# A change to a kernel

A Trainium2 kernel in Tile for eight cores. Each change is traced through the code before it is run; then its result is given, and at the end why.

## The inputs

From the reference program:

~~~python
kernel_name = 'mk_prb_d2_jaxref_r4_c83c49'
~~~

The reference program's inputs, by name, type and shape, before any split over the cores:

~~~text
L0_attn_x: bfloat16 [4, 2048, 256]
L0_attn_Wa: bfloat16 [256, 256]
L0_attn_Wx: bfloat16 [256, 256]
L0_attn_ba: bfloat16 [256]
L0_attn_bx: bfloat16 [256]
L0_attn_Lam: bfloat16 [256]
L0_ffn_Wq: bfloat16 [256, 1024]
L0_ffn_bq: bfloat16 [1024]
L0_ffn_Wk: bfloat16 [256, 1024]
L0_ffn_bk: bfloat16 [1024]
L0_ffn_Wv: bfloat16 [256, 1024]
L0_ffn_bv: bfloat16 [1024]
L0_ffn_Wr: bfloat16 [256, 16]
L0_ffn_br: bfloat16 [16]
L0_ffn_Wo: bfloat16 [256, 256]
L0_ffn_bo: bfloat16 [256]
L1_attn_W_q: bfloat16 [256, 256]
L1_attn_b_q: bfloat16 [256]
L1_attn_W_k: bfloat16 [256, 256]
L1_attn_b_k: bfloat16 [256]
L1_attn_W_v: bfloat16 [256, 256]
L1_attn_b_v: bfloat16 [256]
L1_attn_W_o: bfloat16 [256, 256]
L1_attn_b_o: bfloat16 [256]
L1_ffn_W_r: bfloat16 [256, 256]
L1_ffn_W_k: bfloat16 [256, 256]
L1_ffn_W_v: bfloat16 [256, 256]
L1_ffn_mu_r: bfloat16 [256]
L1_ffn_mu_k: bfloat16 [256]
~~~

## The kernel

This version passes the check below.

~~~python
import math
import numpy as np
from concourse import bass, mybir
from concourse.masks import make_identity
F32 = mybir.dt.float32
BF = mybir.dt.bfloat16
I32 = mybir.dt.int32
U32 = mybir.dt.uint32
AF = mybir.ActivationFunctionType
OP = mybir.AluOpType
ds = bass.ds
LN8 = math.log(8.0)
def input_shard_spec():
    return {
        "L0_attn_x": (("core_a", "core_b"), None, None),
        "L0_attn_Wa": (None, "hbm"),
        "L0_attn_Wx": (None, "hbm"),
        "L0_attn_ba": ("hbm",),
        "L0_attn_bx": ("hbm",),
        "L0_attn_Lam": ("hbm",),
    }
def kernel(tc, ins, outs):
    nc = tc.nc
    out = outs[0]
    ins = {k: v[tuple(slice(None) for _ in v.shape)] for k, v in ins.items()}
    V, S, G, PE = nc.vector, nc.scalar, nc.gpsimd, nc.tensor
    pid = nc.partition_id()
    par = pid % 2
    b2 = (pid // 2) * 2
    partner = b2 + (1 - par)
    mask_np = np.zeros((2, 128, 64), np.float32)
    jj_, cc_ = np.meshgrid(np.arange(64), np.arange(64), indexing="ij")
    for p_ in range(2):
        mask_np[p_, :64] = jj_ <= cc_
        mask_np[p_, 64:] = (jj_ <= cc_) if p_ == 1 else (jj_ < cc_)
    me_np = np.zeros((128, 2), np.float32)
    for e_ in range(2):
        me_np[:, e_] = np.where((np.arange(128) // 16) % 2 == e_, 0.25, 0.0)
    mask_d = nc.inline_tensor(mask_np)
    me_d = nc.inline_tensor(me_np)
    from contextlib import ExitStack
    with ExitStack() as es:
        cp = es.enter_context(tc.sbuf_pool(name="const", bufs=1))
        ap_ = es.enter_context(tc.sbuf_pool(name="act", bufs=1))
        wp = es.enter_context(tc.sbuf_pool(name="work", bufs=2))
        pp = es.enter_context(tc.psum_pool(name="ps", bufs=1))
        s_es = ExitStack()
        es.callback(s_es.close)
        s_pool = [s_es.enter_context(tc.psum_pool(name="psS0", bufs=3))]
        def psS():
            return s_pool[0].tile([128, 2, 512], F32, name="S", tag="S", bufs=3)
        def psS1():
            return s_pool[0].tile([128, 3, 512], F32, name="S1", tag="S1", bufs=2)
        def switch_spool():
            s_es.close()
            s_pool[0] = s_es.enter_context(tc.psum_pool(name="psS1", bufs=2, reuse_waits="tile"))
        def psA():
            return pp.tile([128, 512], F32, name="acc", tag="acc", bufs=1)
        def psM(shape=(128, 512), dt=F32):
            return pp.tile(list(shape), dt, name="m", tag="m", bufs=1)
        ET = mybir.EngineType
        ms = ExitStack()
        es.callback(ms.close)
        ms.enter_context(tc.manual_schedule(engines={ET.PE, ET.Activation, ET.DVE}))
        PB = 7
        identf = cp.tile([128, 128], F32, name="identf")
        make_identity(nc, identf[:])
        ident = cp.tile([128, 128], BF, name="ident")
        V.tensor_copy(ident[:], identf[:])
        epad = cp.tile([128, 384], BF, name="epad")
        G.memset(epad[:], 0.0)
        G.tensor_copy(epad[:, 128:256], identf[:])
        ones = cp.tile([128, 128], BF, name="ones")
        G.memset(ones[:], 1.0)
        onesf = cp.tile([128, 128], F32, name="onesf")
        G.memset(onesf[:], 1.0)
        quarter = cp.tile([128, 1], F32, name="quarter")
        G.memset(quarter[:], 0.25)
        wz = wp.tile([128, 512], BF, name="wz", tag="ts3", bufs=1)
        G.memset(wz[:], 0.0)
        warm = psS()
        for i in range(30):
            PE.matmul(warm[:, i % 2, :], lhsT=wz[:, 0:128], rhs=wz[:], start=True, stop=True)
        eps = cp.tile([128, 1], F32, name="eps")
        G.memset(eps[:], 1e-5)
        dum = cp.tile([128, 1], F32, name="dum")
        S.activation(dum[:], eps[:], AF.Sqrt)
        hl8 = cp.tile([128, 1], F32, name="hl8")
        G.memset(hl8[:], -0.5 * LN8)
        x_all = ap_.tile([128, 2, 8, 256], BF, name="x_all")
        xv = ins["L0_attn_x"].flatten().rearrange("(n p two c) -> p two n c", n=8, p=128, two=2, c=256)
        for n in range(0, 8, 2):
            nc.sync.dma_start(out=x_all[:, 0, n:n + 2, :], in_=xv[:, 0, n:n + 2, :])
            S.dma_start(out=x_all[:, 1, n:n + 2, :], in_=xv[:, 1, n:n + 2, :])
        def load(eng, name, shape, src, dt=BF):
            t = cp.tile(shape, dt, name="c_" + name)
            eng.dma_start(out=t[:], in_=src)
            return t
        k2 = lambda a: a.rearrange("(k p) n -> p k n", p=128)
        row = lambda a: a.rearrange("(o n) -> o n", o=1)
        col2 = lambda a: a.rearrange("(k p) -> p k", p=128)
        Wa = load(nc.sync, "Wa", [128, 2, 128], k2(ins["L0_attn_Wa"][:, :]))
        Wx = load(nc.sync, "Wx", [128, 2, 128], k2(ins["L0_attn_Wx"][:, :]))
        rgc = cp.tile([128, 3], BF, name="rgc")
        for i, n in enumerate(["L0_attn_ba", "L0_attn_bx", "L0_attn_Lam"]):
            nc.sync.dma_start(out=rgc[:, i:i + 1], in_=ins[n].rearrange("(p o) -> p o", o=1))
        Wr = load(nc.sync, "Wr", [128, 2, 16], k2(ins["L0_ffn_Wr"][:, :]))
        br = load(nc.sync, "br", [1, 16], row(ins["L0_ffn_br"]))
        Wqkv = ap_.tile([128, 3, 2, 1024], BF, name="Wqkv", tag="ev")
        Wq = Wqkv[:, 0]
        nc.sync.dma_start(out=Wq, in_=k2(ins["L0_ffn_Wq"][:, :]))
        Wk = Wqkv[:, 1]
        nc.sync.dma_start(out=Wk, in_=k2(ins["L0_ffn_Wk"][:, :]))
        Wv = Wqkv[:, 2]
        nc.sync.dma_start(out=Wv, in_=k2(ins["L0_ffn_Wv"][:, :]))
        b3 = ap_.tile([1, 3, 1024], BF, name="b3", tag="t6")
        for i, n in enumerate(["L0_ffn_bq", "L0_ffn_bk", "L0_ffn_bv"]):
            nc.sync.dma_start(out=b3[:, i, :], in_=row(ins[n]))
        Wo = load(nc.sync, "Wo", [128, 2, 256], k2(ins["L0_ffn_Wo"][:, :]))
        bo = load(nc.sync, "bo", [1, 256], row(ins["L0_ffn_bo"]))
        W1q = load(nc.sync, "W1q", [128, 2, 256], k2(ins["L1_attn_W_q"][:, :]))
        W1k = load(nc.sync, "W1k", [128, 2, 256], k2(ins["L1_attn_W_k"][:, :]))
        W1v = load(nc.sync, "W1v", [128, 2, 256], k2(ins["L1_attn_W_v"][:, :]))
        W1o = load(nc.sync, "W1o", [128, 2, 256], k2(ins["L1_attn_W_o"][:, :]))
        Fr = load(nc.sync, "Fr", [128, 2, 256], k2(ins["L1_ffn_W_r"][:, :]))
        Fk = load(nc.sync, "Fk", [128, 2, 256], k2(ins["L1_ffn_W_k"][:, :]))
        Fv = load(nc.sync, "Fv", [128, 2, 256], k2(ins["L1_ffn_W_v"][:, :]))
        c1b = cp.tile([128, 5, 2], BF, name="c1b")
        for i, n in enumerate(["L1_attn_b_q", "L1_attn_b_k", "L1_attn_b_v", "L1_ffn_mu_r", "L1_ffn_mu_k"]):
            nc.sync.dma_start(out=c1b[:, i, :], in_=col2(ins[n]))
        b1o = load(nc.sync, "b1o", [1, 256], row(ins["L1_attn_b_o"]))
        maskb = load(G, "maskb", [128, 64], mask_d[ds(par, 1), :, :].rearrange("o p c -> p (o c)"))
        me = load(G, "me", [128, 2], me_d[:, :], F32)
        def newton_rstd(var, n):
            v = wp.tile([128, n], F32, name="nr_v", tag="nr_v%d" % n)
            V.tensor_scalar(v[:], var, 1e-5, None, OP.add)
            ti = wp.tile([128, n], I32, name="nr_t", tag="nr_t%d" % n)
            V.tensor_scalar(ti[:], v[:].bitcast(I32), 1, None, OP.logical_shift_right)
            y = wp.tile([128, n], F32, name="nr_y", tag="nr_y%d" % n)
            V.tensor_scalar(y[:].bitcast(I32), ti[:], -1.0, 1597463007.0, OP.mult, OP.add)
            V.tensor_scalar(v[:], v[:], -0.5, None, OP.mult)
            a = wp.tile([128, n], F32, name="nr_a", tag="nr_a%d" % n)
            for _ in range(3):
                V.tensor_tensor(a[:], y[:], y[:], OP.mult)
                V.tensor_tensor(a[:], a[:], v[:], OP.mult)
                V.scalar_tensor_tensor(y[:], a[:], 1.5, y[:], OP.add, OP.mult)
            return y
        ab = cp.tile([128, 3], F32, name="ab")
        am = cp.tile([128, 1], F32, name="am")
        wrf = cp.tile([128, 2, 16], F32, name="wrf")
        G.tensor_copy(wrf[:], Wr[:])
        G.tensor_scalar(ab[:], rgc[:], 0.5, None, OP.mult)
        xnT = ap_.tile([128, 2, 2, 1024], BF, name="xnT", tag="t_xnT")
        xn = ap_.tile([128, 2, 8, 256], BF, name="xn", tag="t_xn")
        mv = cp.tile([128, 2, 8, 2], F32, name="mv")
        ssq = cp.tile([128, 5, 2], F32, name="ssq")
        junk = wp.tile([128, 256], BF, name="junk", tag="ts2")
        on_act = [(0, 1), (1, 1), (0, 3), (1, 3), (0, 5)]
        for a, (t, n) in enumerate(on_act):
            S.activation(junk[:], x_all[:, t, n, :], AF.Square, accum_out=ssq[:, a, 1:2])
            S.activation(junk[:], x_all[:, t, n, :], AF.Identity, accum_out=ssq[:, a, 0:1])
        for n in range(8):
            for t in range(2):
                if (t, n) not in on_act:
                    st = wp.tile([128, 6], F32, name="bn", tag="bn", bufs=4)
                    V.bn_stats(st[:], x_all[:, t, n, :])
                    V.bn_aggr(mv[:, t, n, :], st[:])
        V.tensor_scalar(ssq[:], ssq[:], 1.0 / 256, None, OP.mult)
        m2 = cp.tile([128, 5], F32, name="m2")
        V.tensor_tensor(m2[:], ssq[:, :, 0], ssq[:, :, 0], OP.mult)
        V.tensor_tensor(ssq[:, :, 1], ssq[:, :, 1], m2[:], OP.subtract)
        V.tensor_scalar(ssq[:, :, 1], ssq[:, :, 1], 0.0, None, OP.max)
        V.tensor_copy(mv[:, :, 1:5:2, :], ssq[:, 0:4, :].rearrange("p (n t) s -> p t n s", t=2))
        V.tensor_copy(mv[:, 0, 5, :], ssq[:, 4, :])
        sd = cp.tile([128, 16], F32, name="sd")
        S.activation(sd[:].rearrange("p (t n) -> p t n", t=2), mv[:, :, :, 1], AF.Sqrt, bias=eps[:])
        rs = cp.tile([128, 16], F32, name="rs")
        V.reciprocal(rs[:], sd[:])
        nmr = cp.tile([128, 16], F32, name="nmr")
        V.scalar_tensor_tensor(nmr[:].rearrange("p (t n) -> p t n", t=2), mv[:, :, :, 0], -1.0,
                               rs[:].rearrange("p (t n) -> p t n", t=2), OP.mult, OP.mult)
        xm_ps = psA()
        cnt = 0
        for t in range(2):
            for n0 in (0, 4):
                for n in range(n0, n0 + 4):
                    j = t * 8 + n
                    if n in (1, 4, 6):
                        S.activation(xn[:, t, n, :], x_all[:, t, n, :], AF.Identity, bias=nmr[:, j:j + 1],
                                     scale=rs[:, j:j + 1])
                    else:
                        V.tensor_scalar(xn[:, t, n, :], x_all[:, t, n, :], mv[:, t, n, 0:1], rs[:, j:j + 1],
                                        OP.subtract, OP.mult)
        S.activation(am[:], ab[:, 2:3], AF.Tanh)
        for t in range(2):
            for n0 in (0, 4):
                tp = s_pool[0].tile([128, 2, 4, 128], BF, name="tpS", tag="S", bufs=3)
                for n in range(4):
                    for k in range(2):
                        PE.transpose(tp[:, k, n, :], xn[:, t, n0 + n, k * 128:(k + 1) * 128], ident[:])
                        PE.matmul(xm_ps[:, k:k + 1], lhsT=xn[:, t, n0 + n, k * 128:(k + 1) * 128],
                                  rhs=ones[:, 0:1], start=(cnt == 0 and k == 0), stop=(cnt == 15),
                                  skip_group_check=True)
                    cnt += 1
                dst = xnT[:, :, t, n0 * 128:(n0 + 4) * 128].rearrange("p k (n c) -> p k n c", n=4)
                if n0 == 0:
                    S.copy(dst, tp[:])
                else:
                    V.tensor_copy(dst, tp[:])
        tha = ap_.tile([128, 2, 1024], F32, name="tha", tag="b8a")
        thu = ap_.tile([128, 2, 2, 1024], BF, name="thu", tag="b8d")
        sqbt = ap_.tile([128, 2, 2048], BF, name="sqbt", tag="b8e")
        thx, u = thu[:, 0], thu[:, 1]
        sq, bt = sqbt[:, 0, :], sqbt[:, 1, :]
        atat = ap_.tile([128, 2, 2048], F32, name="atat", tag="b16")
        at, at2 = atat[:, 0, :], atat[:, 1, :]
        def gate(W, o, bi, t):
            ps = psS()
            for h in range(2):
                for k in range(2):
                    PE.matmul(ps[:, h, :], lhsT=W[:, k, :], rhs=xnT[:, k, t, h * 512:(h + 1) * 512],
                              start=(k == 0), stop=(k == 1))
            S.activation(o[:, t, :], ps[:].rearrange("p a b -> p (a b)"), AF.Tanh, bias=ab[:, bi:bi + 1], scale=0.5)
        G.tensor_scalar(am[:], am[:], 0.5, 0.5, OP.mult, OP.add)
        G.tensor_scalar(am[:], am[:], 1.0, None, OP.min)
        xm = cp.tile([128, 2], F32, name="xm")
        V.tensor_copy(xm[:], xm_ps[:, 0:2])
        lg_ps = psM()
        for k in range(2):
            PE.matmul(lg_ps[0:1, 0:16], lhsT=xm[:, k:k + 1], rhs=wrf[:, k, :], start=(k == 0), stop=(k == 1))
        rt = cp.tile([1, 64], F32, name="rt")
        lg = rt[:, 0:16]
        V.scalar_tensor_tensor(lg, lg_ps[0:1, 0:16], 1.0 / 2048, br[:], OP.mult, OP.add)
        l8 = rt[:, 16:24]
        V.max(l8, lg)
        idx = cp.tile([1, 8], U32, name="idx")
        V.max_index(idx[:], l8, lg)
        V.tensor_scalar(rt[:, 24:25], l8[:, 0:1], -1.0, None, OP.mult)
        e16 = cp.tile([1, 16], F32, name="e16")
        S.activation(e16[:], lg, AF.Exp, bias=rt[:, 24:25], accum_out=rt[:, 25:26])
        S.activation(rt[:, 28:32], l8[:, 0:4], AF.Exp, bias=rt[:, 24:25])
        hs = [nc.values_load(idx[0:1, j:j + 1], min_val=0, max_val=15) for j in range(4)]
        Wqs = cp.tile([128, 2, 4, 64], BF, name="Wqs")
        Wks = cp.tile([128, 2, 4, 64], BF, name="Wks")
        Wvs = cp.tile([128, 2, 4, 64], BF, name="Wvs")
        bsr = cp.tile([1, 3, 4, 64], BF, name="bsr")
        for j in range(2):
            V.tensor_copy(Wqs[:, :, j, :], Wq[:, :, ds(hs[j] * 64, 64)])
            V.tensor_copy(Wks[:, :, j, :], Wk[:, :, ds(hs[j] * 64, 64)])
        for j in range(4):
            G.tensor_copy(bsr[:, :, j, :], b3[:, :, ds(hs[j] * 64, 64)])
        V.reciprocal(rt[:, 26:27], rt[:, 25:26])
        V.tensor_scalar(rt[:, 27:28], rt[:, 26:27], -1.0, None, OP.mult)
        S.activation(rt[:, 36:40], rt[:, 28:32], AF.Exp, scale=rt[:, 26:27], bias=rt[:, 27:28],
                     accum_out=rt[:, 33:34])
        S.activation(rt[:, 34:35], rt[:, 27:28], AF.Exp)
        V.scalar_tensor_tensor(rt[:, 35:36], rt[:, 34:35], 12.0, rt[:, 33:34], OP.mult, OP.add)
        V.reciprocal(rt[:, 32:33], rt[:, 35:36])
        g = rt[:, 40:44]
        V.tensor_scalar(g, rt[:, 36:40], rt[:, 32:33], None, OP.mult)
        gate(Wa, tha, 0, 0)
        gate(Wa, tha, 0, 1)
        gate(Wx, thx, 1, 0)
        for j in range(2, 4):
            V.tensor_copy(Wqs[:, :, j, :], Wq[:, :, ds(hs[j] * 64, 64)])
            V.tensor_copy(Wks[:, :, j, :], Wk[:, :, ds(hs[j] * 64, 64)])
        g_ps = psM()
        for i in range(3):
            for pr in range(2):
                PE.matmul(g_ps[:, 6 + i * 2 + pr:7 + i * 2 + pr],
                          lhsT=bsr[0:1, i, 2 * pr:2 * pr + 2, :].rearrange("p a b -> p (a b)"),
                          rhs=ones[0:1, 0:1], start=True, stop=True, skip_group_check=True)
        PE.matmul(g_ps[:, 0:4], lhsT=onesf[0:1, 0:128], rhs=g, start=True, stop=True, skip_group_check=True)
        PE.matmul(g_ps[0:64, 4:6], lhsT=onesf[0:1, 0:64], rhs=rt[:, 40:44:2], start=True, stop=True,
                  skip_group_check=True, tile_position=(0, 0))
        PE.matmul(g_ps[64:128, 4:6], lhsT=onesf[0:1, 0:64], rhs=rt[:, 41:44:2], start=True, stop=True,
                  skip_group_check=True, tile_position=(0, 64))
        gb = cp.tile([128, 12], F32, name="gb")
        V.tensor_copy(gb[:], g_ps[:, 0:12])
        gall = gb[:, 0:6]
        bsel = gb[:, 6:12].rearrange("p (a b) -> p a b", a=3)
        g2 = cp.tile([128, 2], F32, name="g2")
        V.scalar_tensor_tensor(g2[:], gall[:, 4:6], 0.125, gall[:, 4:6], OP.mult, OP.mult)
        for j in range(4):
            V.tensor_scalar(Wvs[:, :, j, :], Wv[:, :, ds(hs[j] * 64, 64)], gall[:, j:j + 1], None, OP.mult)
        QT = ap_.tile([128, 2, 1024], BF, name="QT")
        KT = ap_.tile([128, 2, 2048], BF, name="KT")
        V0 = ap_.tile([128, 16, 256], BF, name="V0")
        def projQ(pr, hlist=(0, 1)):
            for h in hlist:
                ps = psM()
                for k in range(2):
                    PE.matmul(ps[:], lhsT=Wqs[:, k, 2 * pr:2 * pr + 2, :].rearrange("p a b -> p (a b)"),
                              rhs=xnT[:, k, ds(par, 1), h * 512:(h + 1) * 512], start=(k == 0), stop=(k == 1))
                V.tensor_scalar(QT[:, pr, h * 512:(h + 1) * 512], ps[:], bsel[:, 0, pr:pr + 1], g2[:, pr:pr + 1],
                                OP.add, OP.mult)
        def projK(pr, q, ps=None):
            ps = psM() if ps is None else ps
            for k in range(2):
                PE.matmul(ps[:], lhsT=Wks[:, k, 2 * pr:2 * pr + 2, :].rearrange("p a b -> p (a b)"),
                          rhs=xnT[:, k, q // 2, (q % 2) * 512:(q % 2 + 1) * 512], start=(k == 0), stop=(k == 1))
            V.tensor_scalar(KT[:, pr, q * 512:(q + 1) * 512], ps[:], bsel[:, 1, pr:pr + 1], None, OP.add)
        def projV(kt0):
            ps = psM((128, 2, 256))
            for q in range(2):
                kt = kt0 + q
                for k in range(2):
                    PE.matmul(ps[:, q, :], lhsT=xnT[:, k, kt // 8, (kt % 8) * 128:(kt % 8 + 1) * 128],
                              rhs=Wvs[:, k, :, :].rearrange("p a b -> p (a b)"), start=(k == 0), stop=(k == 1))
            V.tensor_copy(V0[:, kt0:kt0 + 2, :], ps[:])
        at_tv = at.rearrange("p (i two) -> p two i", two=2)
        u_tv = u.rearrange("p t i -> p (t i)").rearrange("p (i two) -> p two i", two=2)
        def wide(kind, a, t):
            ps = psS()
            if kind == "V":
                pv = ps[:].rearrange("p a (b c) -> p (a b) c", b=2)
                for q in range(4):
                    kt = a + q
                    for k in range(2):
                        PE.matmul(pv[:, q, :], lhsT=xnT[:, k, kt // 8, (kt % 8) * 128:(kt % 8 + 1) * 128],
                                  rhs=Wvs[:, k, :, :].rearrange("p a b -> p (a b)"), start=(k == 0), stop=(k == 1))
                V.tensor_copy(V0[:, a:a + 4, :], pv)
                return
            for h in range(2):
                for k in range(2):
                    PE.matmul(ps[:, h, :], lhsT=Wks[:, k, 2 * a:2 * a + 2, :].rearrange("p a b -> p (a b)"),
                              rhs=xnT[:, k, t, h * 512:(h + 1) * 512], start=(k == 0), stop=(k == 1))
            V.tensor_scalar(KT[:, a, t * 1024:(t + 1) * 1024], ps[:].rearrange("p a b -> p (a b)"),
                            bsel[:, 1, a:a + 1], None, OP.add)
        projQ(0, (0,))
        wide("K", 0, 0)
        gate(Wx, thx, 1, 1)
        S.activation(tha[:], tha[:], AF.Exp, bias=hl8[:], scale=-0.5 * LN8)
        wide("V", 0, 0)
        wide("K", 0, 1)
        for kt in (4, 8, 12):
            wide("V", kt, 0)
        V.tensor_scalar(at_tv, tha[:], 1.0, am[:], OP.min, OP.mult)
        for t in range(2):
            G.tensor_scalar(thx[:, t, :], thx[:, t, :], 1.0, None, OP.add)
            G.tensor_tensor(u_tv[:, t, :], thx[:, t, :], xnT[:, ds(par, 1), t, :].rearrange("p o i -> p (o i)"),
                            OP.mult)
        G.tensor_tensor(at2, at, at, OP.mult)
        yt = ap_.tile([128, 2048], BF, name="yt", tag="t6")
        yown = ap_.tile([128, 1024], BF, name="yown")
        yrec = ap_.tile([128, 1024], BF, name="yrec")
        ytv = yt[:].rearrange("p (i two) -> p two i", two=2)
        RG = [list(range(8))]
        def bcast(ev, mine, rep):
            with tc.collective(replica_groups=RG, shared_outs=[ev], sems=1) as cc:
                (recv,) = cc.sems
                cc.remote_dma_broadcast_einops(ev, mine, remote_sem=recv, repeat=rep)
                cc.wait_inc(recv, 16, acquire=[ev])
        def rg_sqrt():
            S.activation(sq, at2, AF.Sqrt, bias=quarter[:], scale=-0.25)
        def rg_bt(t):
            sl = slice(t * 1024, (t + 1) * 1024)
            V.tensor_tensor(bt[:, sl], sq[:, sl], u.rearrange("p t i -> p (t i)")[:, sl], OP.mult)
        def rg_scan(q):
            sl = slice(q * 512, (q + 1) * 512)
            V.tensor_tensor_scan(yt[:, sl], at[:, sl], bt[:, sl], 0.0 if q == 0 else yt[:, q * 512 - 1:q * 512],
                                 OP.mult, OP.add)
        def rg_send():
            ysend = ap_.tile([128, 1024], BF, name="ysend", tag="b8a")
            V.tensor_copy(ysend[:], ytv[:, ds(1 - par, 1), :].rearrange("p o i -> p (o i)"))
            G.tensor_copy(yown[:], ytv[:, ds(par, 1), :].rearrange("p o i -> p (o i)"))
            yev = ap_.tile([128, 8, 1024], BF, name="yev", tag="ev", bufs=1)
            bcast(yev[:], ysend[:], "R p f -> S p R f")
            G.tensor_copy(yrec[:], yev[:, ds(partner, 1), :].rearrange("p o i -> p (o i)"))
        bvg = cp.tile([128, 2], BF, name="bvg")
        crow = cp.tile([1, 256], BF, name="crow")
        c1 = cp.tile([128, 5, 2], F32, name="c1")
        crow1 = cp.tile([1, 256], BF, name="crow1")
        FT = [cp.tile([128, 2, 256], BF, name="FT%d" % i) for i in range(3)]
        WrT, WkT, WvT = FT
        def prep_rows():
            V.tensor_tensor(bvg[:], bsel[:, 2, :], gall[:, 4:6], OP.mult)
            G.tensor_copy(c1[:], c1b[:])
            ps = psM()
            for pr in range(2):
                PE.matmul(ps[0:1, 0:256], lhsT=bvg[:, pr:pr + 1], rhs=Wo[:, pr, :], start=(pr == 0),
                          stop=(pr == 1), skip_group_check=True)
            for k in range(2):
                PE.matmul(ps[0:1, 256:512], lhsT=c1b[:, 2, k:k + 1], rhs=W1o[:, k, :], start=(k == 0),
                          stop=(k == 1), skip_group_check=True)
            V.tensor_tensor(crow[:], ps[0:1, 0:256], bo[:], OP.add)
            V.tensor_tensor(crow1[:], ps[0:1, 256:512], b1o[:], OP.add)
        def prep_w(wi):
            W, WT = (Fr, Fk, Fv)[wi], FT[wi]
            tp = psM((128, 2, 2, 128), BF)
            for dblk in range(2):
                for cblk in range(2):
                    PE.transpose(tp[:, cblk, dblk, :], W[:, dblk, cblk * 128:(cblk + 1) * 128], ident[:])
            V.tensor_scalar(WT[:].rearrange("p k (d c) -> p k d c", d=2), tp[:], 0.5 if wi == 2 else 1.0, None,
                            OP.mult)
        rexp = []
        for e in range(2):
            r_ = cp.tile([128, 4, 4, 32], BF, name="rexp%d" % e)
            G.memset(r_[:], 0.0)
            rexp.append(r_)
        L = {}
        def alloc_l1():
            L["x1"] = ap_.tile([128, 8, 256], F32, name="x1", tag="b8d")
            L["xn1T"] = ap_.tile([128, 2, 16, 2, 64], BF, name="xn1T", tag="t_xnT")
            L["ppad"] = ap_.tile([128, 2, 1025], BF, name="ppad", tag="b8e")
            G.memset(L["ppad"][:, :, 0:1], 0.0)
            L["K1T"] = ap_.tile([128, 2, 2048], BF, name="K1T", tag="t_xn")
            L["Q1T"] = ap_.tile([128, 2, 2, 1024], BF, name="Q1T", tag="b8a")
            L["V1"] = ap_.tile([128, 16, 8, 64], BF, name="V1", tag="b16")
            G.memset(L["V1"][:], 0.0)
            G.memset(L["V1"][:, :, :, 16:17], 1.0)
            G.memset(L["V1"][:, :, :, 32:33], 1.0)
        hi, lo, lo1, lo2 = [], [], [], []
        clock = [0.0, 0.0]
        def bg(lst, delay, fn, tag=None):
            lst.append((delay, fn, tag))
        last = {}
        phase = [0]
        queues = (("hi", hi), ("lo", lo), ("lo1", lo1), ("lo2", lo2))
        def pop(nm, q):
            _, fn, _ = q.pop(0)
            last[nm] = clock[0]
            fn()
        def run_bg(n):
            for _ in range(n):
                for nm, q in queues[:3 + phase[0]]:
                    if q and clock[0] >= last.get(nm, -1e9) + q[0][0]:
                        pop(nm, q)
                        break
        def require(tag):
            for nm, q in queues:
                while any(t[2] == tag for t in q):
                    pop(nm, q)
        def flush(q):
            while q:
                q.pop(0)[1]()
        OnTs = {}
        def units0(c, pr):
            st = {}
            if pr == 0:
                OnTs[c] = wp.tile([128, 2, 512], BF, name="OnT", tag="OnT")
            OnT = OnTs[c]
            def mk(kt):
                def emS():
                    s = psS()
                    for hh in range(2):
                        PE.matmul(s[:, hh, :], lhsT=KT[64 * hh:64 * hh + 64, pr, kt * 128:(kt + 1) * 128],
                                  rhs=QT[64 * hh:64 * hh + 64, pr, c * 512:(c + 1) * 512], start=True, stop=True,
                                  tile_position=(64 * hh, 0))
                    return s
                def emE(s):
                    P = wp.tile([128, 3, 512], BF, name="P", tag="P", bufs=PB)
                    S.activation(P[:, 0:2, :], s[:], AF.Exp)
                    cur, lev = P[:, 0:2, :], 0
                    stack = st.setdefault("stk", [])
                    while stack and stack[-1][0] == lev:
                        _, o = stack.pop()
                        a = wp.tile([128, 2, 512], BF, name="ts%d" % lev, tag="ts%d" % lev, bufs=2 if lev < 3 else 1)
                        (G if lev == 0 and (kt // 2) % 2 == 1 and kt < 15 else V).tensor_tensor(a[:], o, cur, OP.add)
                        cur, lev = a[:], lev + 1
                    stack.append((lev, cur))
                    return P
                def emPV(P):
                    if kt == 0:
                        st["O"] = psA()
                    O = st["O"]
                    for hh in range(2):
                        j = 2 * pr + hh
                        PE.matmul(O[64 * hh:64 * hh + 64, :], lhsT=V0[:, kt, j * 64:(j + 1) * 64], rhs=P[:, hh, :],
                                  start=(kt == 0), stop=(kt == 15), skip_group_check=True,
                                  tile_position=(0, 64 * hh))
                    if kt == 12:
                        require(("q10", "q2", "prep", "none")[2 * c + pr])
                    if kt == 15:
                        O_sb = wp.tile([128, 512], F32, name="O_sb", tag="O_sb")
                        V.tensor_copy(O_sb[:], O[:])
                        T = st["stk"][0][1]
                        rx = wp.tile([128, 8, 64], BF, name="rx", tag="rx")
                        def n1():
                            nat = psM()
                            for qt in range(4):
                                for hh in range(2):
                                    PE.matmul(nat[:, qt * 2 + hh:qt * 2 + hh + 1],
                                              lhsT=T[:, hh, qt * 128:(qt + 1) * 128], rhs=ones[:, 0:1], start=True,
                                              stop=True, skip_group_check=True)
                            rn = wp.tile([128, 8], F32, name="rn", tag="rn")
                            V.reciprocal(rn[:], nat[:, 0:8])
                            G.tensor_copy(rx[:], rn[:, :, None].broadcast_to([128, 8, 64]))
                        def n2():
                            R = psM()
                            for qt in range(4):
                                PE.matmul(R[:, qt * 128:(qt + 1) * 128],
                                          lhsT=rx[:, 2 * qt:2 * qt + 2, :].rearrange("p a b -> p (a b)"),
                                          rhs=ident[:], start=True, stop=True, skip_group_check=True)
                            V.tensor_tensor(OnT[:, pr, :], O_sb[:], R[:], OP.mult)
                            if pr == 1:
                                last["lo"] = clock[0]
                                last["lo1"] = clock[0] + 18000
                                last["lo2"] = clock[0] + 20000
                                post0(c, OnT)
                                ffn(c)
                        bg(hi, 0, n1)
                        bg(hi, 1800, n2)
                return emS, emE, emPV, 904
            return [mk(kt) for kt in range(16)]
        own = {}
        def post0(c, OnT):
            q = lo
            vv = wp.tile([128, 4], F32, name="vv1", tag="vv1")
            mv1 = wp.tile([128, 4, 2], F32, name="mv1", tag="mv1")
            own[c] = wp.tile([128, 2, 512], BF, name="xown", tag="xown")
            def pX(n):
                if c == 0 and n == 0:
                    alloc_l1()
                x1 = L["x1"]
                i = 4 * c + n
                X = psM()
                tk = slice(n * 128, (n + 1) * 128)
                for pr in range(2):
                    PE.matmul(X[:, 0:256], lhsT=OnT[:, pr, tk], rhs=Wo[:, pr, :], start=(pr == 0), stop=False)
                PE.matmul(X[:, 0:256], lhsT=ones[0:1, 0:128], rhs=crow[:], start=False, stop=False)
                PE.matmul(X[:, 0:256], lhsT=yown[:, i * 128:(i + 1) * 128],
                          rhs=epad[:, ds(128 - 128 * par, 256)], start=False, stop=False)
                PE.matmul(X[:, 0:256], lhsT=yrec[:, i * 128:(i + 1) * 128],
                          rhs=epad[:, ds(128 * par, 256)], start=False, stop=True)
                V.tensor_tensor(x1[:, i, :], X[:, 0:256],
                                x_all[:, ds(par, 1), i, :].rearrange("p o c -> p (o c)"), OP.add)
                st = wp.tile([128, 6], F32, name="bn", tag="bn", bufs=4)
                V.bn_stats(st[:], x1[:, i, :])
                V.bn_aggr(mv1[:, n, :], st[:])
            def pT():
                V.tensor_copy(vv[:], mv1[:, :, 1])
                rs = newton_rstd(vv[:], 4)
                tp = psM((128, 2, 4, 128), BF)
                for n in range(4):
                    i = 4 * c + n
                    xo = wp.tile([128, 256], BF, name="xo", tag="xo", bufs=4)
                    V.tensor_scalar(xo[:], L["x1"][:, i, :], mv1[:, n, 0:1], rs[:, n:n + 1], OP.subtract, OP.mult)
                    xos.append(xo)
            def pT2():
                tp = psM((128, 2, 4, 128), BF)
                for n in range(4):
                    for k in range(2):
                        PE.transpose(tp[:, k, n, :], xos[n][:, k * 128:(k + 1) * 128], ident[:])
                V.tensor_copy(own[c][:].rearrange("p k (n c) -> p k n c", n=4), tp[:])
                ev = ap_.tile([128, 8, 1024], BF, name="xev", tag="ev", bufs=1)
                bcast(ev[:], own[c][:].rearrange("p k i -> p (k i)"), "R p f -> S p R f")
                evv = ev[:].rearrange("p r (k kt j) -> p r k kt j", k=2, kt=8)
                for k in range(2):
                    for t in range(2):
                        G.tensor_copy(L["xn1T"][:, k, 8 * c:8 * c + 8, t, :],
                                      evv[:, ds(b2 + t, 1), k, :, :].rearrange("p o kt j -> p (o kt) j"))
                G.tensor_copy(L["ppad"][:, :, 1 + 512 * c:513 + 512 * c],
                              ev[:, ds(partner, 1), :].rearrange("p o (k i) -> p (o k) i", k=2))
            def pQ(m):
                ps = psM()
                for k in range(2):
                    PE.matmul(ps[:], lhsT=W1q[:, k, m * 128:(m + 1) * 128], rhs=own[c][:, k, :], start=(k == 0),
                              stop=(k == 1))
                for e in range(2):
                    V.tensor_scalar(L["Q1T"][:, m, e, c * 512:(c + 1) * 512], ps[:], c1[:, 0, m:m + 1],
                                    me[:, e:e + 1], OP.add, OP.mult)
            def pK(m, h):
                ps = psM()
                r0 = 8 * c + 4 * h
                for k in range(2):
                    PE.matmul(ps[:], lhsT=W1k[:, k, m * 128:(m + 1) * 128],
                              rhs=L["xn1T"][:, k, r0:r0 + 4, :, :].rearrange("p a b j -> p (a b j)"),
                              start=(k == 0), stop=(k == 1))
                V.tensor_scalar(L["K1T"][:, m, r0 * 128:(r0 + 4) * 128], ps[:], c1[:, 1, m:m + 1], None, OP.add)
            def pV(kt0, m):
                ps = psM((128, 4, 128))
                for q_ in range(4):
                    for k in range(2):
                        PE.matmul(ps[:, q_, :],
                                  lhsT=L["xn1T"][:, k, kt0 + q_, :, :].rearrange("p b j -> p (b j)"),
                                  rhs=W1v[:, k, m * 128:(m + 1) * 128], start=(k == 0), stop=(k == 1))
                psv = ps[:].rearrange("p q (j e d) -> p q j e d", j=4, e=2)
                for e in range(2):
                    V.tensor_copy(L["V1"][:, kt0:kt0 + 4, 4 * m:4 * m + 4, 48 * e:48 * e + 16], psv[:, :, :, e, :])
            xos = []
            for n in range(4):
                bg(lo, 1500 if n == 0 else 0, lambda n=n: pX(n), (c, 0))
            bg(lo, 0, pT, (c, 0))
            bg(lo, 2700, pT2, (c, 0))
            for m in range(2):
                q = (lo, lo1)[m]
                bg(q, 900, lambda m=m: pQ(m), (c, m))
                for h in range(2):
                    bg(q, (7200, 0)[m] if h == 0 else 0, lambda m=m, h=h: pK(m, h), (c, m))
                for h in range(2):
                    bg(q, 0, lambda m=m, h=h: pV(8 * c + 4 * h, m), (c, m))
        def ffn(c):
            F = {}
            def f0():
                for nm, tg_ in (("xp", "ts0"), ("df", "ts0"), ("xr", "ts1"), ("xk", "ts1"), ("kk", "ts2")):
                    F[nm] = wp.tile([128, 2, 512], BF, name=nm, tag=tg_, bufs=2)
                xp, df, xr, xk = F["xp"], F["df"], F["xr"], F["xk"]
                V.tensor_copy(xp[:], L["ppad"][:, :, ds(512 * c + par, 512)])
                V.tensor_tensor(df[:], own[c][:], xp[:], OP.subtract)
                for k in range(2):
                    V.scalar_tensor_tensor(xk[:, k, :], df[:, k, :], c1[:, 4, k:k + 1], xp[:, k, :], OP.mult, OP.add)
                    V.scalar_tensor_tensor(xr[:, k, :], df[:, k, :], c1[:, 3, k:k + 1], xp[:, k, :], OP.mult, OP.add)
            def fk(d):
                xk, kk = F["xk"], F["kk"]
                ps = psM()
                for k in range(2):
                    PE.matmul(ps[:], lhsT=WkT[:, k, d * 128:(d + 1) * 128], rhs=xk[:, k, :], start=(k == 0),
                              stop=(k == 1))
                V.tensor_scalar(kk[:, d, :], ps[:], 0.0, None, OP.max)
                V.tensor_tensor(kk[:, d, :], kk[:, d, :], kk[:, d, :], OP.mult)
            ths = {}
            def fr(n):
                rp = psM((128, 2, 256))
                for q_ in range(2):
                    tk = slice((n + q_) * 128, (n + q_ + 1) * 128)
                    for k in range(2):
                        PE.matmul(rp[:, q_, :], lhsT=F["xr"][:, k, tk], rhs=WrT[:, k, :], start=(k == 0), stop=(k == 1))
                ths[n] = rp
            def fr2(n):
                th = wp.tile([128, 2, 256], BF, name="th", tag="th", bufs=1)
                S.activation(th[:], ths[n][:], AF.Tanh, scale=0.5)
                ths[n] = th
            def fv(n):
                vp = psM((128, 2, 256))
                for q_ in range(2):
                    tk = slice((n + q_) * 128, (n + q_ + 1) * 128)
                    for k in range(2):
                        PE.matmul(vp[:, q_, :], lhsT=F["kk"][:, k, tk], rhs=WvT[:, k, :], start=(k == 0), stop=(k == 1))
                f = wp.tile([128, 2, 256], F32, name="f", tag="f", bufs=1)
                V.scalar_tensor_tensor(f[:], ths[n][:], 1.0, vp[:], OP.add, OP.mult)
                i = 4 * c + n
                G.tensor_tensor(L["x1"][:, i:i + 2, :], L["x1"][:, i:i + 2, :], f[:], OP.add)
            q = lo2
            tg = ("f", c)
            bg(q, 0, f0, tg)
            bg(q, 4000, lambda: fk(0), tg)
            bg(q, 1200, lambda: fk(1), tg)
            for n in (0, 2):
                bg(q, 1200, lambda n=n: fr(n), tg)
                bg(q, 700, lambda n=n: fr2(n), tg)
                bg(q, 700, lambda n=n: fv(n), tg)
        CH = [(0, 512), (512, 384), (896, 128)]
        Ons = {}
        def units1(ci, m, e):
            q0c, wc = CH[ci]
            gi = 2 * m + e
            K1T, Q1T, V1 = L["K1T"], L["Q1T"], L["V1"]
            if gi == 0:
                Ons[ci] = wp.tile([128, 4, 512], BF, name="On", tag="On", bufs=1)
            On = Ons[ci]
            spans = [(kt, max(0, 64 * kt - q0c)) for kt in range((q0c + wc) // 64)]
            nfull = q0c // 64
            full, dg = spans[:nfull + 1], spans[nfull + 1:]
            if wc == 512:
                order = full + [dg[i] for p in (6, 5, 4) for i in (p, 6 - p)] + [dg[3]]
            else:
                order = full + dg
            rows, cur, o = [], [], 0
            for kt, a in order:
                while a < wc:
                    w = min(wc - a, 512 - o)
                    cur.append((kt, a, o, w))
                    o += w
                    a += w
                    if o == 512:
                        rows.append(cur)
                        cur, o = [], 0
            if cur:
                rows.append(cur)
            banks = [(j, b) for b in rows for j in range(4)]
            tot = lambda b: b[1][-1][2] + b[1][-1][3]
            fulls = [b for b in banks if tot(b) == 512]
            part = [b for b in banks if tot(b) < 512]
            groups = [fulls[3 * i:3 * i + 3] for i in range(len(fulls) // 3)]
            rest = fulls[3 * (len(fulls) // 3):]
            if rest:
                groups.append(rest + ([part.pop(0)] if part else []))
            while part:
                groups.append(part[:3])
                part = part[3:]
            npv = sum(len(b[1]) for gr in groups for b in gr)
            st = {"n": 0}
            seen = set()
            def mk(ui, gr):
                def view(t):
                    ws = [tot(b) for b in gr]
                    if all(w == ws[0] for w in ws):
                        return t[:, 0:len(gr), 0:ws[0]]
                    return t[:].rearrange("p a b -> p (a b)")[:, 0:sum(ws)]
                def emS():
                    if ui == 0:
                        require((min(ci, 1), m))
                    s = psS1()
                    mx = max(len(b[1]) for b in gr)
                    for si in range(mx):
                        for bi, (j, sp) in enumerate(gr):
                            if si < len(sp):
                                kt, a, o, w = sp[si]
                                PE.matmul(s[:, bi, o:o + w],
                                          lhsT=K1T[32 * j:32 * j + 32, m, kt * 128:(kt + 1) * 128],
                                          rhs=Q1T[32 * j:32 * j + 32, m, e, q0c + a:q0c + a + w],
                                          start=True, stop=True, skip_group_check=True, tile_position=(32 * j, 0))
                    return s
                def emE(s):
                    P = wp.tile([128, 3, 512], BF, name="P", tag="P", bufs=PB)
                    S.activation(view(P), view(s), AF.Exp)
                    bi = 0
                    while bi < len(gr):
                        sp = gr[bi][1]
                        be = bi
                        while be < len(gr) and gr[be][1] == sp:
                            be += 1
                        for kt, a, o, w in sp:
                            d0 = 64 * kt - q0c
                            if d0 < 0 or a >= d0 + 64:
                                continue
                            mo = a - d0
                            mw = min(64 - mo, w)
                            v = P[:, bi:be, o:o + mw]
                            V.tensor_tensor(v, v, maskb[:, None, mo:mo + mw].broadcast_to([128, be - bi, mw]),
                                            OP.mult)
                        bi = be
                    return P
                def emPV(P):
                    if ui == 0:
                        st["O"] = psA()
                    O = st["O"]
                    mx = max(len(b[1]) for b in gr)
                    for si in range(mx):
                        for bi, (j, sp) in enumerate(gr):
                            if si < len(sp):
                                kt, a, o, w = sp[si]
                                st["n"] += 1
                                PE.matmul(O[32 * j:32 * j + 32, a:a + w],
                                          lhsT=V1[:, kt, 4 * m + j, 32 * e:32 * e + 32], rhs=P[:, bi, o:o + w],
                                          start=(j not in seen), stop=(st["n"] > npv - 4), skip_group_check=True,
                                          tile_position=(0, 32 * j))
                                seen.add(j)
                    if ui == len(groups) - 1:
                        norm1(ci, m, e, O, On)
                cols = sum(tot(b) for b in gr)
                return emS, emE, emPV, cols * 0.833 + 51
            return [mk(ui, gr) for ui, gr in enumerate(groups)]
        def norm1(ci, m, e, O, On):
            q0c, wc = CH[ci]
            nq = wc // 128
            gi = 2 * m + e
            O_sb = wp.tile([128, 512], F32, name="O_sb", tag="O_sb")
            V.tensor_copy(O_sb[:, 0:wc], O[:, 0:wc])
            x1 = L["x1"]
            def n1():
                nat = psM()
                for qt in range(nq):
                    PE.matmul(nat[:, qt * 4:qt * 4 + 4], lhsT=O_sb[:, qt * 128:(qt + 1) * 128],
                              rhs=identf[:, 16 * (1 - e):128:32], start=True, stop=True, skip_group_check=True)
                rn = wp.tile([128, 4, 4], F32, name="rn1", tag="rn1")
                V.reciprocal(rn[:, 0:nq, :], nat[:, 0:4 * nq].rearrange("p (a b) -> p a b", b=4))
                V.tensor_copy(rexp[e][:, 0:nq, :, 16 * e:16 * e + 16],
                              rn[:, 0:nq, :, None].broadcast_to([128, nq, 4, 16]))
            def n2():
                R = psM()
                for qt in range(nq):
                    PE.matmul(R[:, qt * 128:(qt + 1) * 128],
                              lhsT=rexp[e][:, qt, :, :].rearrange("p a b -> p (a b)"), rhs=ident[:],
                              start=True, stop=True, skip_group_check=True)
                V.tensor_tensor(On[:, gi, 0:wc], O_sb[:, 0:wc], R[:, 0:wc], OP.mult)
            def pj(n):
                if n == 0:
                    require(("f", min(ci, 1)))
                gs = range(3) if gi == 2 else (3,)
                X = psM()
                tk = slice(n * 128, (n + 1) * 128)
                for a, g_ in enumerate(gs):
                    PE.matmul(X[:, 0:256], lhsT=On[:, g_, tk], rhs=W1o[:, g_ // 2, :], start=(a == 0),
                              stop=(gi == 3))
                if gi == 2:
                    PE.matmul(X[:, 0:256], lhsT=ones[0:1, 0:128], rhs=crow1[:], start=False, stop=True)
                i = q0c // 128 + n
                if gi == 2:
                    V.tensor_tensor(x1[:, i, :], X[:, 0:256], x1[:, i, :], OP.add)
                else:
                    ob = wp.tile([128, 256], BF, name="ob", tag="ob", bufs=3)
                    V.tensor_tensor(ob[:], X[:, 0:256], x1[:, i, :], OP.add)
                    ev = ap_.tile([128, 8, 256], BF, name="oev", tag="oev", bufs=2)
                    bcast(ev[:], ob[:], "R p f -> S p R f")
                    nc.sync.dma_start(out=ov[i], in_=ev[:].rearrange("p (b t) f -> p b (t f)", b=4))
            bg(hi, 1200, n1)
            bg(hi, 1200, n2)
            if gi >= 2:
                for n in range(nq):
                    bg(hi, 1200 if n == 0 else 0, lambda n=n: pj(n))
        ov = out[:, :, :].flatten().rearrange("(b i p f) -> i p b f", b=4, i=8, p=128, f=512)
        ms.close()
        ms.enter_context(tc.manual_schedule(engines={ET.PE, ET.Activation}))
        bg(lo, 0, lambda: projQ(1, (0,)), "q10")
        for q_ in range(4):
            bg(lo, 0, lambda q_=q_: projK(1, q_), "q10")
        bg(lo, 0, lambda: projQ(0, (1,)), "q2")
        bg(lo, 0, lambda: projQ(1, (1,)), "q2")
        bg(lo, 0, prep_rows, "prep")
        for wi in range(3):
            bg(lo, 0, lambda wi=wi: prep_w(wi), "prep")
        bg(hi, 4500, rg_sqrt, "rg")
        for t in range(2):
            bg(hi, 1800, lambda t=t: rg_bt(t), "rg")
        for q_ in range(4):
            bg(hi, 1000, lambda q_=q_: rg_scan(q_), "rg")
        bg(hi, 0, rg_send, "rg")
        last["hi"] = 0.0
        U0 = []
        for c in range(2):
            for pr in range(2):
                U0 += units0(c, pr)
        Ss, Pq = {}, {}
        n0 = len(U0)
        for i in range(3):
            Ss[i] = U0[i][0]()
        U1 = []
        S1 = {}
        for p in range(n0 // 2):
            for i in (2 * p, 2 * p + 1):
                Pq[i] = U0[i][1](Ss.pop(i))
                clock[0] += U0[i][3]
            for i in (2 * p + 3, 2 * p + 4):
                if i < n0:
                    Ss[i] = U0[i][0]()
            if 2 * p + 2 == n0:
                switch_spool()
                phase[0] = 1
                for m in range(2):
                    for e in range(2):
                        U1 += units1(0, m, e)
                for i in range(2):
                    S1[i] = U1[i][0]()
            run_bg(1)
            for i in (2 * p, 2 * p + 1):
                U0[i][2](Pq.pop(i))
            run_bg(1)
        i = 0
        nch = 1
        while i < len(U1):
            Pc = U1[i][1](S1.pop(i))
            clock[0] += U1[i][3]
            if i + 2 >= len(U1) and nch < len(CH):
                for m in range(2):
                    for e in range(2):
                        U1 += units1(nch, m, e)
                nch += 1
            if i + 2 < len(U1):
                S1[i + 2] = U1[i + 2][0]()
            run_bg(1)
            U1[i][2](Pc)
            run_bg(1)
            i += 1
        while hi or lo:
            assert not lo and not lo2
            flush(hi)
~~~

## The check

Each version is built for the chip and then run in the instruction-level simulator with its race detector on. The run must end, and the outputs must be finite and agree with the reference within bounds. A version can fail by a data race, a semaphore race, a deadlock, NaN or inf, wrong values, a read of memory that it has not written, or a refusal by the build. The simulator fills memory that was never written with NaN and refuses most reads of bytes that still belong to an earlier tile. Tile gives a tile its slot at its first write; tiles of one tag take their slots in the order in which the code first writes them, while other ready work may be reordered; a deadlock over slots is found when the kernel is built.

## Change 1, to the kernel above

~~~diff
--- before.py
+++ after.py
@@ -63,6 +63,11 @@
         es.callback(ms.close)
         ms.enter_context(tc.manual_schedule(engines={ET.PE, ET.Activation, ET.DVE}))
         PB = 7
+        x_all = ap_.tile([128, 2, 8, 256], BF, name="x_all")
+        xv = ins["L0_attn_x"].flatten().rearrange("(n p two c) -> p two n c", n=8, p=128, two=2, c=256)
+        for a, b in ((0, 2), (2, 4), (4, 8)):
+            nc.sync.dma_start(out=x_all[:, 0, a:b, :], in_=xv[:, 0, a:b, :])
+            S.dma_start(out=x_all[:, 1, a:b, :], in_=xv[:, 1, a:b, :])
         identf = cp.tile([128, 128], F32, name="identf")
         make_identity(nc, identf[:])
         ident = cp.tile([128, 128], BF, name="ident")
@@ -79,7 +84,7 @@
         wz = wp.tile([128, 512], BF, name="wz", tag="ts3", bufs=1)
         G.memset(wz[:], 0.0)
         warm = psS()
-        for i in range(30):
+        for i in range(28):
             PE.matmul(warm[:, i % 2, :], lhsT=wz[:, 0:128], rhs=wz[:], start=True, stop=True)
         eps = cp.tile([128, 1], F32, name="eps")
         G.memset(eps[:], 1e-5)
@@ -87,11 +92,6 @@
         S.activation(dum[:], eps[:], AF.Sqrt)
         hl8 = cp.tile([128, 1], F32, name="hl8")
         G.memset(hl8[:], -0.5 * LN8)
-        x_all = ap_.tile([128, 2, 8, 256], BF, name="x_all")
-        xv = ins["L0_attn_x"].flatten().rearrange("(n p two c) -> p two n c", n=8, p=128, two=2, c=256)
-        for n in range(0, 8, 2):
-            nc.sync.dma_start(out=x_all[:, 0, n:n + 2, :], in_=xv[:, 0, n:n + 2, :])
-            S.dma_start(out=x_all[:, 1, n:n + 2, :], in_=xv[:, 1, n:n + 2, :])
         def load(eng, name, shape, src, dt=BF):
             t = cp.tile(shape, dt, name="c_" + name)
             eng.dma_start(out=t[:], in_=src)
@@ -332,15 +332,15 @@
         gate(Wx, thx, 1, 1)
         S.activation(tha[:], tha[:], AF.Exp, bias=hl8[:], scale=-0.5 * LN8)
         wide("V", 0, 0)
+        V.tensor_scalar(at_tv, tha[:], 1.0, am[:], OP.min, OP.mult)
         wide("K", 0, 1)
         for kt in (4, 8, 12):
             wide("V", kt, 0)
-        V.tensor_scalar(at_tv, tha[:], 1.0, am[:], OP.min, OP.mult)
+        G.tensor_tensor(at2, at, at, OP.mult)
         for t in range(2):
             G.tensor_scalar(thx[:, t, :], thx[:, t, :], 1.0, None, OP.add)
             G.tensor_tensor(u_tv[:, t, :], thx[:, t, :], xnT[:, ds(par, 1), t, :].rearrange("p o i -> p (o i)"),
                             OP.mult)
-        G.tensor_tensor(at2, at, at, OP.mult)
         yt = ap_.tile([128, 2048], BF, name="yt", tag="t6")
         yown = ap_.tile([128, 1024], BF, name="yown")
         yrec = ap_.tile([128, 1024], BF, name="yrec")
@@ -412,11 +412,15 @@
             G.memset(L["V1"][:, :, :, 32:33], 1.0)
         hi, lo, lo1, lo2 = [], [], [], []
         clock = [0.0, 0.0]
-        def bg(lst, delay, fn, tag=None):
-            lst.append((delay, fn, tag))
         last = {}
         phase = [0]
         queues = (("hi", hi), ("lo", lo), ("lo1", lo1), ("lo2", lo2))
+        def bg(lst, delay, fn, tag=None):
+            if not lst:
+                for nm, q in queues:
+                    if q is lst:
+                        last[nm] = max(last.get(nm, -1e9), clock[0])
+            lst.append((delay, fn, tag))
         def pop(nm, q):
             _, fn, _ = q.pop(0)
             last[nm] = clock[0]
@@ -435,6 +439,10 @@
             while q:
                 q.pop(0)[1]()
         OnTs = {}
+        pend = []
+        def drain(k):
+            while len(pend) > k:
+                pend.pop(0)()
         def units0(c, pr):
             st = {}
             if pr == 0:
@@ -451,6 +459,9 @@
                 def emE(s):
                     P = wp.tile([128, 3, 512], BF, name="P", tag="P", bufs=PB)
                     S.activation(P[:, 0:2, :], s[:], AF.Exp)
+                    pend.append(lambda: tree(P))
+                    return P
+                def tree(P):
                     cur, lev = P[:, 0:2, :], 0
                     stack = st.setdefault("stk", [])
                     while stack and stack[-1][0] == lev:
@@ -459,7 +470,6 @@
                         (G if lev == 0 and (kt // 2) % 2 == 1 and kt < 15 else V).tensor_tensor(a[:], o, cur, OP.add)
                         cur, lev = a[:], lev + 1
                     stack.append((lev, cur))
-                    return P
                 def emPV(P):
                     if kt == 0:
                         st["O"] = psA()
@@ -474,9 +484,11 @@
                     if kt == 15:
                         O_sb = wp.tile([128, 512], F32, name="O_sb", tag="O_sb")
                         V.tensor_copy(O_sb[:], O[:])
-                        T = st["stk"][0][1]
                         rx = wp.tile([128, 8, 64], BF, name="rx", tag="rx")
                         def n1():
+                            while pend and len(st["stk"]) > 1 or st["stk"][0][0] < 4:
+                                pend.pop(0)()
+                            T = st["stk"][0][1]
                             nat = psM()
                             for qt in range(4):
                                 for hh in range(2):
@@ -499,7 +511,7 @@
                                 last["lo2"] = clock[0] + 20000
                                 post0(c, OnT)
                                 ffn(c)
-                        bg(hi, 0, n1)
+                        bg(hi, 4400, n1)
                         bg(hi, 1800, n2)
                 return emS, emE, emPV, 904
             return [mk(kt) for kt in range(16)]
@@ -801,7 +813,7 @@
         bg(lo, 0, prep_rows, "prep")
         for wi in range(3):
             bg(lo, 0, lambda wi=wi: prep_w(wi), "prep")
-        bg(hi, 4500, rg_sqrt, "rg")
+        bg(hi, 6500, rg_sqrt, "rg")
         for t in range(2):
             bg(hi, 1800, lambda t=t: rg_bt(t), "rg")
         for q_ in range(4):
@@ -834,9 +846,11 @@
                 for i in range(2):
                     S1[i] = U1[i][0]()
             run_bg(1)
+            drain(3)
             for i in (2 * p, 2 * p + 1):
                 U0[i][2](Pq.pop(i))
             run_bg(1)
+            drain(2)
         i = 0
         nch = 1
         while i < len(U1):
~~~

### Trace

1. The hunks in order.
 - `x_all` and its loads move ahead of `identf`. The chunks become (0,2), (2,4), (4,8).
 - The warm loop goes from 30 to 28 matmuls into `warm`, tag S.
 - The old load block goes.
 - `at_tv` (V, into `atat`) moves before `wide("K", 0, 1)`. The `at2` product (G) moves before the `thx`/`u` loop.
 - `bg` now sets `last[nm]` when it appends to an empty list.
 - `pend` and `drain` are new. The addition tree of `units0` moves from `emE` to a deferred `tree(P)` (tags P, ts0 to ts3).
 - `n1` finishes the tree before taking `T`, and its delay goes 0 to 4400.
 - `rg_sqrt` is delayed 6500.
 - The main loop calls `drain(3)` and `drain(2)`. The U1 loop has no drain.

2. Loads: (0,2), (2,4), (4,8) cover n = 0..7 on both `t` halves, from the same queues (SP and ACT). Every reader of `x_all` still follows. `x_all` has its own tag in `ap_`. Closed.

3. Warm loop: `warm[:, i % 2, :]` still writes both halves, and nothing reads them. Closed.

4. `at_tv`: it reads `tha` after the Exp and `am` after both G operations on it, all traced above. `at2` reads `at`, written just above on V, and G touches only SBUF. Tile tracks both dependencies. Closed.

5. Do the closures hold? `pend.append(lambda: tree(P))` binds the `P` local to that `emE` call. `tree` uses `kt` from `mk` and `st` from `units0`. `pend` is first in, first out, so the stack merges in kt order. Closed.

6. P slots, `PB = 7`: after `drain(2)` two trees are pending, the next two `emE` make four, and an even P also waits for its odd partner. At most about five P are held. Closed for the main loop.

7. End of the main loop, p = 31 (units 60 to 63, kt = 12..15 of c = 1, pr = 1). `pend` is [60, 61, 62, 63]. `drain(3)` traces tree 60 and `drain(2)` traces tree 61. The loop ends with trees 62 and 63 untraced; only `n1` can trace them. At that point the stack holds level 3 (kt 0-7, tag ts2), level 2 (kt 8-11, ts1) and level 1 (kt 12-13, ts0). The question is what is traced in between: `f0` also uses ts0 and ts1.

8. The background clock is run by hand. After the `emE` pair of p it is (2p+2)*904, with two pops per p.
 - p = 0..2 pop six `lo` items. p = 3 (7232) pops `rg_sqrt` and a seventh. p = 4 (9040) and p = 5 (10848) pop `rg_bt` (due 9032 and 10840) plus `lo`. p = 6 and 7 pop scans and the last `lo`. p = 8 pops a scan; p = 9 (18080) pops the last scan and the send.
 - `n1` of (0,0) was queued behind these; due 22480, it runs at p = 12 (23504), and `n2` at p = 13 (25312, due 25304).
 - `n1` of (0,1) is queued at p = 15 (28928) on an empty `hi`; due 33328, it runs at p = 18. `n2` is due 36152 and runs at p = 19 (36160). It sets `last["lo1"]` = 54160 and `last["lo2"]` = 56160, then calls `post0(0)` and `ffn(0)`. The new `max` in `bg` keeps those larger values.

9. From there `lo` goes: pX at p = 20 and 21, pT at p = 22, pT2 at p = 24 (due 44284), pQ(0) at p = 25. `n1` and `n2` of (1,0) run at p = 26 and 27. pK(0,·) is due 54208 and both run at p = 29 (54240); both pV run at p = 30 (56048). `lo` is empty. `lo1` has five items, due from 55060.

10. p = 31, clock 57856: `phase[0] = 1` opens `lo2`. First pop: `lo1` pQ(1). After the PV of kt 15, `bg(hi, 4400, n1)` on an empty `hi` sets `last["hi"]` = 57856, so `n1` is due at 62256. Second pop: `lo1` pK.

11. U1 loop: chunk 0 has widths 512, 448, ..., 64, in total 2304 columns, so four full rows and one of 256. Times four j that is 16 full banks, and the first five groups have 1536 columns, 1330.5 each.
 - i = 0 (59186): pops pK, pV of `lo1`.
 - i = 1 (60517): the first pop is the last pV. At the second, `hi` is not due, `lo` and `lo1` are empty, and `lo2` is due since 56160 with delay 0: `f0` of c = 0 is traced.
 - `n1` becomes due only at i = 3 (63178).
 So `f0` comes in the code before trees 62 and 63. None of the `require` calls on this path names `n1`.

12. Slots of ts0, `bufs=2`. One slot is held by the sum of kt 12-13, call it A. Its only reader is the level-1 merge inside tree 63. `f0` writes `V.tensor_copy(xp[:], ...)`, which takes the other slot, then `V.tensor_tensor(df[:], ...)`, which needs a second one. That must be A's.
 - A is released after the merge of A with B, the level-0 sum of P62 and P63.
 - B is itself a ts0 tile, first written after `xp` and `df` in the code, so it needs a slot behind them.
 - `xp` is released only after its reads in `xk` and `xr`, which need `df`.
 So df waits for A, A waits for B, and B waits for a slot behind df. Could the scheduler write B first? Tiles of one tag are first written in code order, so no.

13. ts1 is also tight: one slot holds kt 8-11 until tree 63, while `xr` and `xk` want both slots. That is a second form of the same cycle. In the version before, all trees were traced inside `emE`, before `f0` could be popped; the cycle is new.

14. The remaining places: P between loop end and `n1` is P62, P63 plus four U1 tiles, six of seven, so no problem. `T` in ts3 (`bufs=1`) of earlier blocks is read by its `n1` at p = 12, 18 and 26, before the next block's ts3 write at its kt 15. Closed.

15. Weighing: the loads, moved products and closures hold. The undrained trees 62 and 63 straddle `f0`, and ts0 then has three tiles in a circular wait for two slots. This follows from code order alone, on every schedule, and is met at build. The forecast is a slot deadlock.

Verdict before the run: it deadlocks (chance of passing: 4 in 100).

### Result

The version deadlocked.

~~~text
concourse.bass_interp.DeadlockException: Deadlock detected!
Tile df_1531 (needed by I-1536, InstTensorTensor from kernel.py::612) is waiting for a slot of tag 'ts0' of pool 'work' (bufs=2); all of that tag's slots are held by ts0_1471, xp_1530.
If the tiles on a line above must be live at the same time, raise bufs= for their tag or give some of them another tag.
Core 0, ins I-1537, InstTensorScalarPtr from kernel.py::614 deadlocked waiting for instruction I-1536, InstTensorTensor from kernel.py::612 to complete in instruction I-1537
Core 0, ins I-1538, InstTensorScalarPtr from kernel.py::615 deadlocked waiting for instruction I-1536, InstTensorTensor from kernel.py::612 to complete in instruction I-1538
Core 0, ins I-1538, InstTensorScalarPtr from kernel.py::615 deadlocked waiting for instruction I-1537, InstTensorScalarPtr from kernel.py::614 to start in instruction I-1538
Core 0, ins I-1539, InstTensorScalarPtr from kernel.py::614 deadlocked waiting for instruction I-1536, InstTensorTensor from kernel.py::612 to complete in instruction I-1539
Core 0, ins I-1540, InstTensorScalarPtr from kernel.py::615 deadlocked waiting for instruction I-1536, InstTensorTensor from kernel.py::612 to complete in instruction I-1540
Core 0, ins I-1540, InstTensorScalarPtr from kernel.py::615 deadlocked waiting for instruction I-1537, InstTensorScalarPtr from kernel.py::614 to start in instruction I-1540
Core 0, ins I-1569, InstTensorTensor from kernel.py::470 deadlocked waiting for instruction I-1536, InstTensorTensor from kernel.py::612 to start in instruction I-1569
Core 0, ins I-1571, InstTensorTensor from kernel.py::470 deadlocked waiting for instruction I-1569, InstTensorTensor from kernel.py::470 to complete in instruction I-1571
Core 0, ins I-1571, InstTensorTensor from kernel.py::470 deadlocked waiting for instruction I-1538, InstTensorScalarPtr from kernel.py::615 to start in instruction I-1571
Core 0, ins I-1573, InstTensorTensor from /opt
~~~

## Trying a fix

Steps 7, 11 and 12 found this fault: `df_1531` waits for tag 'ts0' (bufs=2), held by `ts0_1471` and `xp_1530`. I-1569 at line 470 is likely the deferred tree. A repair must trace trees 62 and 63 before `f0`; emptying `pend` after the main loop does so.

~~~diff
--- before.py
+++ after.py
@@ -852,4 +852,5 @@
             run_bg(1)
             drain(2)
+        drain(0)
         i = 0
         nch = 1
~~~

Trees 62 and 63 now precede every pop of the U1 loop, so ts0 and ts1 are freed before `f0` writes them; at p = 31 both pops still go to `lo1`. `n1` then finds one level-4 entry and pops nothing. The remaining risk is a second cycle in the shifted background order, such as a `psM` tile traced between `fr` and `fr2`; a hand count near i = 40 finds only one, with its S tiles already written. Chance of passing: 85 in 100.

The patched version passed the check.

The run confirms that draining `pend` before the U1 loop ends this slot deadlock, and that nothing behind it fails the check. It does not test the forecast's count near i = 40 separately, and the patched version was not run on a chip. "must trace trees 62 and 63 before `f0`" is too strong: more slots or other tags could also serve. The patch cures the fault and gives up deferring these two trees into the U1 loop.

## Why change 1 failed

The deciding rule is the checker's and is printed with the check: tiles of one tag are first written in the order in which the code writes them. The sum of kt 14-15, whose write must come before the slot of the kt 12-13 sum can be freed, stands in the code after `df`, so it cannot be written before `df`, which waits for that slot. In the kernel before change 1 the tree ran inside `emE`, so every sum was traced before the U1 loop could pop `f0`.

On a chip. The build stops while the instructions are being ordered, so no program exists and nothing reaches a chip.

The trace in hindsight. The cause was right. Steps 10 to 12 decided it, with `f0` traced at 60517 and `n1` due at 62256. One link of step 13's second cycle, in ts1, shows in the message as I-1571 waiting for I-1538 to start; the patched version removes it too, since its drain traces the trees before `f0`.

Step 7 says "p = 31 (units 60 to 63": that pass runs units 62 and 63, and 60 and 61 are carried over in `pend`; its list of four is right.

To carry over. When work that writes pooled tiles is deferred through a list, find where the list is emptied at the end of each phase, and, where a background function sharing those tags is emitted while the list still holds work that writes tiles of those tags and would free their slots, check that the function's tiles can all get slots before that work is done.
